# A change to a kernel

A Trainium2 kernel in Tile. Each change is traced through the code before it is run; then its result is given, and at the end why.

## The inputs

The reference program's inputs, by name, type and shape:

~~~text
x: float32 [3125, 256]
src: int32 [53125]
dst: int32 [53125]
edge_attr_3: float32 [53125, 3]
edge_type_8: int32 [53125]
L0_gnn_Wl1: float32 [256, 256]
L0_gnn_Wr1: float32 [256, 256]
L0_gnn_att1: float32 [4, 64]
L0_gnn_b1: float32 [256]
L0_gnn_Wl2: float32 [256, 256]
L0_gnn_Wr2: float32 [256, 256]
L0_gnn_att2: float32 [1, 256]
L0_gnn_b2: float32 [256]
L0_ffn_W_fx: float32 [256, 512]
L0_ffn_b_fx: float32 [512]
L0_ffn_W_x: float32 [256, 512]
L0_ffn_b_x: float32 [512]
L0_ffn_W_slice: float32 [64, 64]
L0_ffn_b_slice: float32 [64]
L0_ffn_W_q: float32 [64, 64]
L0_ffn_W_k: float32 [64, 64]
L0_ffn_W_v: float32 [64, 64]
L0_ffn_W_out: float32 [512, 256]
L0_ffn_b_out: float32 [256]
L0_ffn_temperature: float32 [1, 8, 1, 1]
L1_gnn_weight: float32 [8, 256, 256]
L1_gnn_h_bias: float32 [256]
L1_gnn_loop_weight: float32 [256, 256]
L1_ffn_W_gat: float32 [256, 16]
L1_ffn_att_src: float32 [4, 4]
L1_ffn_att_dst: float32 [4, 4]
L1_ffn_b_gat: float32 [16]
L1_ffn_ln_gamma: float32 [16]
L1_ffn_ln_beta: float32 [16]
L1_ffn_W1: float32 [4, 256, 512]
L1_ffn_b1: float32 [4, 512]
L1_ffn_W2: float32 [4, 512, 256]
L1_ffn_b2: float32 [4, 256]
L1_ffn_edge_index: int32 [2, 65536]
L2_gnn_W1: float32 [256, 256]
L2_gnn_b1: float32 [256]
L2_gnn_W2: float32 [256, 256]
L2_gnn_b2: float32 [256]
L2_ffn_router_w: float32 [32, 256]
L2_ffn_router_b: float32 [32]
L2_ffn_W1: float32 [32, 256, 64]
L2_ffn_b1: float32 [32, 64]
L2_ffn_W2: float32 [32, 64, 256]
L2_ffn_b2: float32 [32, 256]
L3_gnn_W: float32 [256, 256]
L3_gnn_a_src: float32 [8, 32]
L3_gnn_a_dst: float32 [8, 32]
L3_gnn_edge_W: float32 [256, 3]
L3_gnn_edge_b: float32 [256]
L3_gnn_bias: float32 [256]
L3_ffn_Wg: float32 [256, 8]
L3_ffn_bg: float32 [8]
L3_ffn_W1: float32 [8, 256, 1024]
L3_ffn_b1: float32 [8, 1024]
L3_ffn_W2: float32 [8, 1024, 256]
L3_ffn_b2: float32 [8, 256]
~~~

## The kernel

This version passes the check below. Parts that the changes do not touch are left out, as marked.

~~~python
import itertools
import math
from contextlib import ExitStack
from types import SimpleNamespace
import concourse.bass as bass
import concourse.tile as tile
from concourse import mybir
from concourse._compat import with_exitstack
from concourse.masks import make_identity
F32 = mybir.dt.float32
BF16 = mybir.dt.bfloat16
I32 = mybir.dt.int32
# ... lines 13 to 17 left out
P = 128
D = 256
KD = D // P
N = 3125
NT = (N + P - 1) // P
NP = NT * P
# ... lines 24 to 30 left out
CHUNKS = [(c, min(512, NP - c)) for c in range(0, NP, 512)]
def n_edge_tiles(n_edges):
    return (n_edges + NT * (P - 1)) // P
def parts(tc, a, k, X, XNT):
    nc = tc.nc
    dram, ident, ident_b, lane, ones = k.dram, k.ident, k.ident_b, k.lane, k.ones
# ... lines 37 to 44 left out
    def spread(ap, shape):
        return ap[:, :, None].to_broadcast(shape)
    def root(pool, v, shape, least, name):
        s = pool.tile(shape, F32, name=name + "_s")
        nc.scalar.activation(s, v, AF.Sqrt)
        r = pool.tile(shape, F32, name=name + "_r")
        root_from(s, v, r, least)
        return r
# ... lines 53 to 60 left out
        with tc.tile_pool(name="tp", bufs=4, space=PSUM) as tp:
# ... lines 62 to 70 left out
        with tc.tile_pool(name="ln", bufs=1) as lp:
# ... lines 72 to 110 left out
        nc.vector.tensor_scalar(past, d_i, float(N), None, op0=ALU.is_ge)
# ... lines 112 to 121 left out
        before = sp.tile([P, P], F32, name="before")
# ... lines 123 to 140 left out
        nc.vector.tensor_scalar(pos, w_f, float(NT), DROPPED, op0=ALU.is_ge, op1=ALU.mult)
# ... lines 142 to 151 left out
        nc.gpsimd.iota(tile_no, pattern=[[1, TW]], base=0, channel_multiplier=0,
                       allow_small_or_imprecise_dtypes=True)
# ... lines 154 to 178 left out
        with tc.tile_pool(name=name + "_k", bufs=1) as kp:
# ... lines 180 to 186 left out
        src, dst = a["L1_ffn_edge_index"][0], a["L1_ffn_edge_index"][1]
        with tc.tile_pool(name="route_p", bufs=1) as sp, tc.tile_pool(name="route_w", bufs=2) as sw, \
# ... lines 189 to 211 left out
    def gather(pool, table, width, idx, name="g"):
        g = pool.tile([P, width], F32, name=name)
        gather.last = nc.gpsimd.indirect_dma_start(out=g, out_offset=None, in_=table,
                                                  in_offset=bass.IndirectOffsetOnAxis(ap=idx, axis=0))
        return g
    def one_hot(pool, rec, t):
        oh = pool.tile([P, P], F32, name="oh")
# ... lines 219 to 221 left out
        nc.vector.scalar_tensor_tensor(out_, in_, 0.2, in_, op0=ALU.mult, op1=ALU.max)
    def softmax_edges(T, rec, win, table, width, H, C1, dst_feat, dst_w, logits, M, O, psum,
# ... lines 224 to 226 left out
        with tc.tile_pool(name="eg", bufs=LAG * STEPS + 2) as eg, \
                tc.tile_pool(name="ew", bufs=LAG * STEPS) as ew:
# ... lines 229 to 231 left out
            def steps(t):
# ... lines 233 to 255 left out
                pb = psum.tile([P, H, P], F32, name="pb", bufs=2 if nb == 1 else 1)
# ... lines 257 to 286 left out
                if H == 1:
                    last = nc.vector.scalar_tensor_tensor(ob, ob, ex[:, 1:2], ag, op0=ALU.mult, op1=ALU.add)
# ... lines 289 to 297 left out
    def sum_edges(T, rec, win, table, idx_word, acc, width, count=False):
        with tc.tile_pool(name="sg", bufs=6) as sg, tc.tile_pool(name="sw", bufs=3) as sw, \
# ... lines 300 to 302 left out
            for t in range(T):
# ... lines 304 to 306 left out
                g = gather(sg, table, width, rec_i[:, t, idx_word : idx_word + 1])
                oh = one_hot(sw, rec, t)
                ps = sps.tile([P, width + int(count)], F32, name="sum_ps")
                nc.tensor.matmul(ps[:, :width], oh, g, start=True, stop=True)
                if count:
                    nc.tensor.matmul(ps[:, width : width + 1], oh, ones[:, 0:1], start=True, stop=True)
# ... lines 313 to 348 stand in the diff
        st = pool.tile([E, NP], F32, name=name)
        with tc.tile_pool(name="rt", bufs=2, space=PSUM) as rp:
            for c, n in CHUNKS:
                ps = rp.tile([E, 512], F32, name="rt_ps")
                for i in range(n // P):
                    nc.tensor.transpose(ps[:, i * P : (i + 1) * P], s[:, c // P + i, :], ident)
                nc.vector.tensor_copy(st[:, c : c + n], ps[:, :n])
        return st
    def moe(E, F, gates, w1, b1, w2, b2):
        FC = F // P
        with tc.tile_pool(name="mw", bufs=2) as mw, tc.tile_pool(name="mc", bufs=1) as mc:
            b1_sb = mc.tile([P, E, FC], F32, name="b1_sb")
# ... lines 361 to 364 left out
            with tc.tile_pool(name="mps", bufs=3, space=PSUM) as mps, tc.tile_pool(name="mh", bufs=2) as mh:
# ... lines 366 to 369 left out
                for e in range(E):
# ... lines 371 to 374 left out
                    for c, n in CHUNKS:
                        ht = mh.tile([P, FC, 512], F32, name="ht")
# ... lines 377 to 390 left out
    def gatv2(wl, wr, att, H, rec, win, T, O):
        C = D // H
        table = dram.tile([NP, H * (C + 1)], F32, name=f"gat{H}")
        with tc.tile_pool(name="gp", bufs=1) as gp:
# ... lines 395 to 399 left out
            M = gp.tile([P, NT, H], F32, name="M")
            nc.vector.memset(O[:, :, :, C : C + 1], 1.0)
            att_v = att_r.rearrange("p (h c) -> p h c", h=H)
            def score(m, into):
                nc.vector.tensor_mul(m, m, att_v)
                nc.vector.tensor_reduce(into, m, AX.X, ALU.add)
            with tc.tile_pool(name="gw", bufs=2) as gw, tc.tile_pool(name="gps", bufs=2, space=PSUM) as gps:
# ... lines 407 to 427 left out
        with tc.tile_pool(name="l0", bufs=1) as lp, tc.tile_pool(name="l0w", bufs=2) as lw:
# ... lines 429 to 445 left out
        with tc.tile_pool(name="l0", bufs=1) as lp, tc.tile_pool(name="l0w", bufs=2) as lw:
# ... lines 447 to 455 left out
    def layer_slices():
        H, C, INNER = 8, 64, 512
        PR = H // 2
        with tc.tile_pool(name="sc", bufs=1) as sc, tc.tile_pool(name="sk", bufs=2) as sk:
# ... lines 460 to 527 left out
            at = sc.tile([P, PR, C], F32, name="at")
            vs = sc.tile([P, PR, P], F32, name="vs")
            with tc.tile_pool(name="atp", bufs=1, space=PSUM) as atp:
                for c in range(PR):
                    tb = sk.tile([P, P], F32, name="tb")
# ... lines 533 to 562 left out
                for c in range(PR):
                    tb = sk.tile([P, P], F32, name="tb")
# ... lines 565 to 591 left out
    def layer_rgcn(rec, win, T, deg):
        R = 8
        layernorm()
        table = dram.tile([R * NP, D], F32, name="rel")
        with tc.tile_pool(name="rc", bufs=1) as rc, tc.tile_pool(name="rw", bufs=2) as rw:
# ... lines 597 to 604 left out
            with tc.tile_pool(name="rps", bufs=4, space=PSUM) as rps:
                for t in range(NT):
                    hx = rw.tile([P, R, D], F32, name="hx")
                    for r in range(0, R, 2):
# ... lines 609 to 611 left out
                        if r % 4:
                            nc.scalar.copy(dst_, ps)
# ... lines 614 to 618 left out
                    node_matmul(ps, t, wl, slice(0, D))
                    nc.scalar.copy(acc[:, t, :D], ps)
            sum_edges(T, rec, win, table, 2, acc, D, count=True)
            nc.vector.tensor_scalar_add(deg, acc[:, :, D], 1.0)
            for t in range(NT):
# ... lines 624 to 656 stand in the diff
        WID = H * (C + 1) + H
        layernorm()
        table = dram.tile([NP, WID], F32, name="gmoe")
        with tc.tile_pool(name="gc", bufs=1) as gc:
            wg = kxn(a["L1_ffn_W_gat"], HC, gc, "wg")
            rows = {k: row(a["L1_ffn_" + k], HC, gc, k)
                    for k in ("att_src", "att_dst", "b_gat", "ln_gamma", "ln_beta")}
            S = [P, NT, HC]
            def all_nodes(k):
                return rows[k][:, None, :].to_broadcast(S)
            hg = gc.tile(S, F32, name="hg")
# ... lines 668 to 672 left out
            O = gc.tile([P, NT, H, C + 1], F32, name="O")
            nc.vector.memset(O[:, :, :, C : C + 1], 1.0)
            nc.vector.tensor_copy(O[:, :, :, :C], hg.rearrange("p t (h c) -> p t h c", h=H))
            tb = gc.tile([P, NT, WID], F32, name="tb")
            nc.vector.tensor_copy(tb[:, :, : H * (C + 1)], O.rearrange("p t h c -> p t (h c)"))
            tmp = gc.tile(S, F32, name="tmp")
# ... lines 679 to 684 left out
            M = gc.tile([P, NT, H], F32, name="M")
# ... lines 686 to 694 left out
            gates = gat_gates(gc, O, hg, tmp, rows)
            moe(4, 512, gates, a["L1_ffn_W1"], a["L1_ffn_b1"], a["L1_ffn_W2"], a["L1_ffn_b2"])
    def layer_gcn(rec, win, T, deg):
        with tc.tile_pool(name="nc_", bufs=1) as cp, tc.tile_pool(name="ncw", bufs=2) as cw:
# ... lines 699 to 733 left out
    def layer_switch():
        E, H = 32, 64
        PR = E // 2
        with tc.tile_pool(name="wc", bufs=1) as wc:
# ... lines 738 to 751 left out
            with tc.tile_pool(name="wr", bufs=1) as wr:
# ... lines 753 to 763 left out
            with tc.tile_pool(name="wps", bufs=3, space=PSUM) as wps, tc.tile_pool(name="wh", bufs=2) as wh:
                for c, n in CHUNKS:
                    ht = wh.tile([P, PR, 512], F32, name="hts")
# ... lines 767 to 783 left out
        H, C = 8, 32
# ... lines 785 to 787 left out
        with tc.tile_pool(name="ac", bufs=1) as ac:
# ... lines 789 to 796 left out
            O = ac.tile([P, NT, H, C + 1], F32, name="O")
# ... lines 798 to 843 left out
        E = 8
        with tc.tile_pool(name="fc", bufs=1) as fc:
# ... lines 846 to 858 left out
    with tc.tile_pool(name="gconst", bufs=1) as const:
# ... lines 860 to 881 left out
        with tc.tile_pool(name="rtp", bufs=1) as rtp:
# ... lines 883 to 891 left out
E = 53125
# ... lines 893 to 912 left out
KS = profile()
# ... lines 914 to 916 left out
BATCH = 5
# ... lines 918 to 924 left out
KR = [n - 1 for n in KS]
OFFR = [sum(KR[:g]) for g in range(NT)]
TOTR = sum(KR)
# ... lines 928 to 932 left out
def gather(nc, out_, table, idx):
    return nc.gpsimd.indirect_dma_start(out=out_, out_offset=None, in_=table, in_offset=index(idx))
def scatter(tc, group, table, idx, in_, **bounds):
    s = tc.nc.gpsimd.indirect_dma_start(out=table, out_offset=index(idx), in_=in_, in_offset=None, **bounds)
    tc.declare_no_dep(s.ins, group=group, reason="each node has a row of its own")
    tc.add_to_no_dep_group(group, s.ins)
def pipeline(tc, seq, bufs, lead, fetch, steps, tail, beside=None, pace=2):
    at = SimpleNamespace(fetched=0, step=0, live=0, tails=[])
    n = len(seq)
    def turn():
        for _ in range(2):
            if at.fetched < n and at.live < bufs and at.fetched <= at.step + lead:
                fetch(*seq[at.fetched])
                at.fetched += 1
                at.live += 1
        ended = None
        if at.step < at.fetched or at.fetched == n:
            for j, step in enumerate(steps):
                i = at.step - j
                if 0 <= i < n:
                    done = step(*seq[i])
                    if j == len(steps) - 1:
                        at.live -= done or 0
                        if seq[i][3]:
                            ended = tail(seq[i][0])
            at.step += 1
        for t in list(at.tails):
            done = next(t, None)
            if done is None:
                at.tails.remove(t)
            else:
                at.live -= done
        if ended:
            at.tails.append(ended)
        if beside:
            for _ in range(pace):
                next(beside, None)
# ... lines 970 to 1000 left out
    nc.gpsimd.iota(cls_f, pattern=[[1, DC]], base=0, channel_multiplier=0, allow_small_or_imprecise_dtypes=True)
    before = pool.tile([P, P], F32, name="before")
# ... lines 1003 to 1007 left out
    S = [R, DC, M]
    oh = pool.tile(S, F32, name="oh0")
# ... lines 1010 to 1050 left out
        for _ in range(4):
# ... lines 1052 to 1062 left out
    nc.gpsimd.iota(u, pattern=[[0, RJ // P], [1, P]], base=0, channel_multiplier=0)
# ... lines 1064 to 1066 left out
    nc.vector.tensor_scalar(here, d_i, float(N), None, op0=ALU.is_lt)
# ... lines 1068 to 1094 left out
    nc, dram, ident, ones = tc.nc, k.dram, k.ident, k.ones
# ... lines 1096 to 1100 left out
    with tc.tile_pool(name="pr", bufs=1) as pr, tc.tile_pool(name="prw", bufs=3) as prw, \
# ... lines 1102 to 1112 left out
        nc.gpsimd.iota(n_f, pattern=[[P, NT]], base=0, channel_multiplier=1,
                       allow_small_or_imprecise_dtypes=True)
# ... lines 1115 to 1128 left out
        S = pr.tile([P, NT + 1], F32, name="S")
# ... lines 1130 to 1134 left out
                rows = prw.tile([P, EJ], I32, name="rows", bufs=6)
# ... lines 1136 to 1149 left out
        nc.vector.tensor_scalar(real, n_f, float(N), None, op0=ALU.is_lt)
# ... lines 1151 to 1158 left out
        for _ in by_degree(tc, k, pr, lambda n: prp.tile([P, P], F32, name="s_ps", bufs=2)[:, :n], "perm", cls,
                           NP, KS, (n_f, S[:, :NT], deg), k.perm_d, bad[:, 0:1]):
# ... lines 1161 to 1178 left out
        at = pr.tile([EP, EJ, 3], F32, name="attr")
# ... lines 1180 to 1215 left out
def quick(ctx: ExitStack, tc: tile.TileContext, a: dict, out: bass.AP, k):
    nc, dram, ident, ones = tc.nc, k.dram, k.ident, k.ones
# ... lines 1218 to 1230 left out
    nc.gpsimd.iota(slot, pattern=[[1, KS[0]]], base=0, channel_multiplier=0,
                   allow_small_or_imprecise_dtypes=True)
# ... lines 1233 to 1235 left out
    def pid(g):
        return PRi[:, g, 0:1]
    def table_of(name, width, rows=NP + 1):
# ... lines 1239 to 1244 left out
        ps = psum.tile([P, KD, P], F32, name="tps", bufs=2)
# ... lines 1246 to 1248 left out
    def norm_pieces(pool, psum, gs, into=None, then=()):
# ... lines 1250 to 1252 left out
        var, s_, r = (pool.tile([P, n], F32, name="ln_" + k_) for k_ in ("var", "s", "r"))
# ... lines 1254 to 1275 left out
    def normed(pool, psum, gs, into=None):
        for _ in norm_pieces(pool, psum, gs, into):
# ... lines 1278 to 1282 left out
    def cleared(tin):
        r = tin.shape[0] // P
        for i in range(0, r, 8):
            n = min(8, r - i)
            nc.sync.dma_start(tin[i * P : (i + n) * P, :].rearrange("(r p) d -> p r d", p=P),
                              zeros[:, None, :].to_broadcast([P, n, D]))
            yield 0
    SWE, SWH = 32, 64
    sw_T, sw_in, sw_out = token_tables("sw", 1, SWE, P)
    E3, F3, R3 = 8, 1024, 2 * P
    FC3 = F3 // P
    T3, top_in, top_out = token_tables("top", 2, E3, R3)
    def expert_places(pool, psum, ohs, n_exp, rows, T, pos_i):
        M = NT * len(ohs)
        S = [P, n_exp, M]
        oh = pool.tile(S, F32, name="pl_oh")
# ... lines 1299 to 1303 left out
        before = pool.tile([P, P], F32, name="pl_before")
# ... lines 1305 to 1321 left out
        base = pool.tile([P, n_exp], F32, name="pl_base")
# ... lines 1323 to 1332 left out
        nc.gpsimd.iota(tile_no, pattern=[[1, TW]], base=0, channel_multiplier=0,
                       allow_small_or_imprecise_dtypes=True)
# ... lines 1335 to 1346 left out
    def in_turns(T, steps, beside=None, pace=None):
        with tc.manual_schedule():
            for s in range(T + max(d for _, d in steps)):
                for step, d in steps[::-1]:
                    if 0 <= s - d < T:
                        step(s - d)
                if beside:
                    for _ in range(pace(s)):
                        next(beside, None)
            if beside:
                for _ in beside:
                    pass
    def chunks(g, own=0):
        n = KS[g] + own
        return [(c, min(C4, n - c)) for c in range(0, n, C4)]
    def all_chunks(own=0):
        return [(g, c, n, c + n == KS[g] + own) for g in range(NT) for c, n in chunks(g, own)]
    def weigh(pool, psum, g, L, H, tiles, own=0):
# ... lines 1365 to 1375 left out
        den = pool.tile([P, H], F32, name="den")
# ... lines 1377 to 1405 left out
    def gat(H, table, own_rows, att, gp, mp, sp, psum, opened, finish, beside=None):
        W = D + H
        st = {}
        def fetch(g, c, n, last):
# ... lines 1410 to 1416 left out
        def own(g, c, n, last):
# ... lines 1418 to 1427 left out
        def score(g, c, n, last):
# ... lines 1429 to 1438 left out
    def plain_sum(table, idx, gp, psum, start, tail, beside=None):
        accs, tiles = {}, {}
        def fetch(g, c, n, last):
# ... lines 1442 to 1444 left out
        def add(g, c, n, last):
# ... lines 1446 to 1449 left out
            for s in range(n):
                nc.tensor.matmul(accs[g], ident, t[:, s, :], start=False, stop=(last and s == n - 1))
            return 1
        pipeline(tc, all_chunks(), 12, 8, fetch, (add,), lambda g: tail(g, accs.pop(g)), beside, 4)
    adj = dram.tile([NT, P, NT * P], BF16, name="adj")
    TILES, at = [], 0
    for g in range(NT):
        w = min(10, P // KS[g])
        n = -(-P // w)
        if at % P + n > P:
            at = -(-at // P) * P
        TILES.append((w, n, at))
        at += n
    TB = -(-at // P)
# ... lines 1464 to 1470 stand in the diff
            nc.gpsimd.iota(firsts[:, g, :], pattern=[[w, NJ]], base=w, channel_multiplier=0,
                           allow_small_or_imprecise_dtypes=True)
        j_f = pool.tile([P, 1], F32, name="ep_j")
# ... lines 1474 to 1483 stand in the diff
        pb = pool.tile([P, 2, TOT], F32, name="ep_pb")
        nc.vector.tensor_single_scalar(part, src, P - 1, op=ALU.bitwise_and)
        nc.vector.tensor_copy(pb[:, 0, :], part)
# ... lines 1487 to 1498 stand in the diff
            e = w * KS[g]
            full, rest = P // w, P % w * KS[g]
            rows = slots_of(g).rearrange("(s m) -> s m", s=2)
            r = at % P
            nc.sync.dma_start(W[r : r + full, at // P, :, :e],
                              rows[:, : full * e].rearrange("s (i e) -> i s e", e=e))
            if rest:
                nc.sync.dma_start(W[r + full : r + n, at // P, :, :rest],
                                  rows[:, full * e :].rearrange("s (i e) -> i s e", i=1))
        columns = wp.tile([P, 256], BF16, name="em_c")
# ... lines 1509 to 1553 stand in the diff
    csr_d = dram.tile([RQ * R2W + 48, 1], I32, name="csr_d")
    perm2_d = dram.tile([NP, 4], F32, name="perm2_d")
    def route_lists(pool, psum):
        keys = pool.tile([P, RJ + P], F32, name="rl_k")
# ... lines 1558 to 1565 left out
        at = keys[:, :P].bitcast(mybir.dt.uint32)
# ... lines 1567 to 1572 left out
        base = keys[:, 3 * P : 3 * P + 1]
        nc.gpsimd.iota(base, pattern=[[0, 1]], base=1, channel_multiplier=R1S, allow_small_or_imprecise_dtypes=True)
        nc.vector.tensor_scalar(at_f[:, :RQ], at_f[:, :RQ], base, None, op0=ALU.add)
        yield 0
        ps = psum.tile([P, W1], F32, name="lr", bufs=2)[:RQ, : 2 * P]
# ... lines 1578 to 1583 left out
    def route_pieces(pool):
        pieces = pool.tile([RQ, 2, P], I32, name="rp_at")
        nc.sync.dma_start(pieces, pieces_d)
        G = pool.tile([RQ, P, RC], F32, name="rp_g")
# ... lines 1588 to 1590 left out
    def route_merge(pool, psum, pieces, G):
        Gi = G.bitcast(I32)
        S = [RQ, P, RC]
# ... lines 1594 to 1613 left out
        ps = psum(2)
        nc.tensor.matmul(ps, ones, count, start=True, stop=True)
# ... lines 1616 to 1620 left out
        nc.gpsimd.iota(local, pattern=[[0, 1]], base=2 - 3400 + 24, channel_multiplier=25,
                       allow_small_or_imprecise_dtypes=True)
# ... lines 1623 to 1768 left out
    with tc.tile_pool(name="rt", bufs=1) as rt_pool:
# ... lines 1770 to 1776 left out
        with tc.tile_pool(name="sc", bufs=1) as sc:
# ... lines 1778 to 1899 left out
            with tc.tile_pool(name="sop", bufs=2, space=PSUM) as sop, tc.tile_pool(name="sk", bufs=2) as sk:
# ... lines 1901 to 1915 left out
                def rel_rows(g):
                    hx = sk.tile([P, 8 * D], F32, name="hx")
                    for r in range(0, 8, 2):
                        ps = sop.tile([P, 2 * D], F32, name="hx_ps")
                        f.node_matmul(ps, g, w, slice(r * D, (r + 2) * D))
                        if r % 4:
                            nc.scalar.copy(hx[:, r * D : (r + 2) * D], ps)
                        else:
                            nc.vector.tensor_copy(hx[:, r * D : (r + 2) * D], ps)
                    scatter(tc, "rel", rel_n, pid(g), hx)
# ... lines 1926 to 1928 left out
                    normed(sk, sop, gs)
                    for g in gs:
                        rel_rows(g)
        H, C = 4, 4
# ... lines 1933 to 1938 stand in the diff
            hb = f.row(a["L1_gnn_h_bias"], D, wp, "h_bias")
            wg = f.kxn(a["L1_ffn_W_gat"], HC, wp, "wg")
            at_r = wp.tile([P, 2, HC], F32, name="at_r")
            for i, n in enumerate(("att_src", "att_dst")):
                ap = a["L1_ffn_" + n]
                nc.sync.dma_start(at_r[:, i, :], bass.AP(tensor=ap.tensor, offset=ap.offset, ap=[[0, P], [1, HC]]))
# ... lines 1945 to 1947 left out
            def tail(g, acc):
                nc.vector.scalar_tensor_tensor(X[:, g, :], acc, 0.5 ** 0.5, X[:, g, :], op0=ALU.mult, op1=ALU.add)
                nc.vector.tensor_add(X[:, g, :], X[:, g, :], hb)
                if g % BATCH < BATCH - 1:
                    return
                yield 0
                gs = range(g - BATCH + 1, g + 1)
                yield from norm_pieces(sp, psum, gs)
                tbs = []
                for g_ in gs:
                    ps = psum.tile([P, HC], F32, name="hg_ps", bufs=2)
                    f.node_matmul(ps, g_, wg, slice(0, HC))
# ... lines 1960 to 1965 stand in the diff
                    nc.vector.tensor_reduce(tb[:, H * (C + 1) : H * (C + 3)],
                                            m.rearrange("p s (h c) -> p (s h) c", h=H), AX.X, ALU.add)
                    tbs.append(tb)
                    yield 0
                yield 0
                yield 0
                for g_, tb in zip(gs, tbs):
                    scatter(tc, "gm", gm, pid(g_), tb)
                    yield 0
            merge = route_merge(wp, lambda n: psum.tile([P, P], F32, name="m_ps")[:, :n], pieces, G)
            plain_sum(rel, relz, gp, psum, loop, tail, merge)
            for _ in merge:
                pass
# ... lines 1979 to 1992 stand in the diff
            own[g] = sp.tile([P, GW], F32, name="own", bufs=4)
            gather(nc, own[g], gm, PR2i[:, g, 0:1])
        def fetch(g):
            t = tiles[g] = gp.tile([P, KR[g] + 1, GW], F32, name="gt")
            for i in range(KR[g]):
                gather(nc, t[:, i, :], gm, recs2[:, OFFR[g] + i : OFFR[g] + i + 1])
# ... lines 1999 to 2004 stand in the diff
            nc.vector.tensor_add(L, t[:, :, H * (C + 1) : H * (C + 2)],
                                 own[g][:, None, H * (C + 2) : H * (C + 3)].to_broadcast([P, K + 1, H]))
            f.leaky(L, L)
            nc.vector.tensor_add(L[:, :K, :], L[:, :K, :], pen2[:, :, None].to_broadcast([P, K, H]))
            mx = sp.tile([P, H], F32, name="mx")
            nc.vector.tensor_reduce(mx, L.rearrange("p k h -> p h k"), AX.X, ALU.max)
            nc.vector.tensor_sub(L, L, mx[:, None, :].to_broadcast([P, K + 1, H]))
            nc.scalar.activation(L, L, AF.Exp)
        def add(g):
            K, t, L = KR[g], tiles.pop(g), Ls.pop(g)
            tv = t[:, :, : H * (C + 1)].rearrange("p k (h c) -> p k h c", h=H)
# ... lines 2016 to 2028 stand in the diff
        tb = gc.tile([P, NT, GW], F32, name="tbn")
        nc.sync.dma_start(tb, gm.rearrange("(t p) w -> p t w", p=P))
        O = gc.tile([P, NT, H, C + 1], F32, name="O")
        nc.vector.tensor_copy(O.rearrange("p t h c -> p t (h c)"), tb[:, :, : H * (C + 1)])
        AD = gc.tile([P, NT, H], F32, name="AD")
        nc.vector.tensor_copy(AD, tb[:, :, H * (C + 2) : H * (C + 3)])
        M = gc.tile([P, NT, H], F32, name="M")
        nc.vector.tensor_add(M, tb[:, :, H * (C + 1) : H * (C + 2)], AD)
# ... lines 2037 to 2040 left out
            f.leaky(l, l)
            return l
        with tc.tile_pool(name="gpe", bufs=1, space=PSUM) as gpe:
            f.softmax_edges(T, rec, win, gm, GW, H, C + 1, AD, H, logits, M, O, gpe)
# ... lines 2045 to 2058 stand in the diff
            w2 = pool.tile([P, FC, D], F32, name="x_w2")
            nc.sync.dma_start(w2, a["L1_ffn_W2"][e].rearrange("(f p) d -> p f d", p=P))
# ... lines 2061 to 2114 stand in the diff
        with tc.tile_pool(name="gc", bufs=1) as gc, tc.tile_pool(name="gx", bufs=2) as xp, \
                tc.tile_pool(name="gxp", bufs=1, space=PSUM) as psum:
            for _ in beside_gates(xp, gc, psum):
# ... lines 2118 to 2125 stand in the diff
            for e in range(4):
                nc.vector.scalar_tensor_tensor(X[:, g, :], y[:, e, :], gates[:, g, e : e + 1], X[:, g, :],
                                               op0=ALU.mult, op1=ALU.add)
    xnp = ctx.enter_context(tc.tile_pool(name="xnp", bufs=1))
    XNH = xnp.tile([P, NT, D + 8], F32, name="XN")
# ... lines 2131 to 2133 left out
    rs = dram.tile([SWE, SWH + 1, D + 1], F32, name="rs")
# ... lines 2135 to 2138 left out
    with tc.tile_pool(name="ng", bufs=3) as gp, tc.tile_pool(name="ns", bufs=3) as sp, \
            tc.tile_pool(name="nw", bufs=1) as wp, tc.tile_pool(name="nps", bufs=1, space=PSUM) as psum:
        rw = f.kxn(a["L2_ffn_router_w"], SWE, wp, "rws")
        rb = f.row(a["L2_ffn_router_b"], SWE, wp, "rbs")
        own = wp.tile([P, NT, D], F32, name="own")
        ws = [f.kxn(a[f"L2_gnn_W{i}"], D, wp, f"w{i}") for i in (1, 2)]
# ... lines 2145 to 2152 left out
        def edge_sum(table, tail):
            for gs in batches():
                b = slice(gs[0], gs[-1] + 1)
                F = sp.tile([P, BATCH, D], F32, name="F", bufs=2)
# ... lines 2157 to 2161 left out
            for g in range(NT):
                A = gp.tile([P, NT, P], BF16, name="adj_g")
# ... lines 2164 to 2174 left out
                s_ = sp.tile([P, D], F32, name="sum")
# ... lines 2176 to 2276 left out
        def hidden(j):
            ps = wps.tile([SWH, P], F32, name="wh_ps")
            for c in range(KD):
                nc.tensor.matmul(ps, ld[j][1][:, c, :], xt[j][:, c, :], start=(c == 0), stop=(c == KD - 1))
            xt.pop(j)
            ht[j] = hts[j % 3]
            nc.scalar.activation(ht[j][:SWH, :], ps, AF.Relu, bias=ld[j][2][:SWH, D:])
# ... lines 2284 to 2547 left out
~~~

## The check

Each version is built for the chip and then run in the instruction-level simulator with its race detector on. The run must end, and the outputs must be finite and agree with the reference within bounds. A version can fail by a data race, a semaphore race, a deadlock, NaN or inf, wrong values, a read of memory that it has not written, or a refusal by the build. The simulator fills memory that was never written with NaN and refuses most reads of bytes that still belong to an earlier tile. Tile gives a tile its slot at its first write; tiles of one tag take their slots in the order in which the code first writes them, while other ready work may be reordered; a deadlock over slots is found when the kernel is built.

## Change 1, to the kernel above

~~~diff
--- before.py
+++ after.py
@@ -313,36 +313,37 @@
                 ab = acc[:, bass.ds(bd, 1), :].rearrange("p a w -> p (a w)")
                 last_v.append(nc.vector.tensor_add(ab, ab, ps))
     def first_of(pool, s, best, iota_e, E, name):
-        oh = pool.tile([P, NT, E], F32, name=name)
-        at = pool.tile([P, NT], F32, name=name + "_at")
-        nc.vector.tensor_tensor(oh, s, spread(best, [P, NT, E]), ALU.not_equal)
+        oh = pool.tile([P, s.shape[1], E], F32, name=name)
+        at = pool.tile([P, s.shape[1]], F32, name=name + "_at")
+        nc.vector.tensor_tensor(oh, s, spread(best, [P, s.shape[1], E]), ALU.not_equal)
         nc.vector.scalar_tensor_tensor(oh, oh, 1000.0, iota_e, op0=ALU.mult, op1=ALU.add)
         nc.vector.tensor_reduce(at, oh, AX.X, ALU.min)
-        nc.vector.tensor_tensor(oh, iota_e, spread(at, [P, NT, E]), ALU.is_equal)
+        nc.vector.tensor_tensor(oh, iota_e, spread(at, [P, s.shape[1], E]), ALU.is_equal)
         return oh
     def places(pool, E):
         iota_e = pool.tile([P, NT, E], F32, name="iota_e")
         nc.gpsimd.iota(iota_e, pattern=[[0, NT], [1, E]], base=0, channel_multiplier=0,
                        allow_small_or_imprecise_dtypes=True)
         return iota_e
-    def top2_gates(pool, s, E):
-        iota_e = places(pool, E)
-        m1 = pool.tile([P, NT], F32, name="m1")
+    def top2_gates(pool, s, E, iota_e=None):
+        n = s.shape[1]
+        iota_e = places(pool, E) if iota_e is None else iota_e
+        m1 = pool.tile([P, n], F32, name="m1")
         nc.vector.tensor_reduce(m1, s, AX.X, ALU.max)
         o1 = first_of(pool, s, m1, iota_e, E, "o1")
         nc.vector.scalar_tensor_tensor(s, o1, -BIG, s, op0=ALU.mult, op1=ALU.add)
-        m2 = pool.tile([P, NT], F32, name="m2")
+        m2 = pool.tile([P, n], F32, name="m2")
         nc.vector.tensor_reduce(m2, s, AX.X, ALU.max)
         o2 = first_of(pool, s, m2, iota_e, E, "o2")
-        e2 = pool.tile([P, NT], F32, name="e2")
+        e2 = pool.tile([P, n], F32, name="e2")
         nc.vector.tensor_sub(e2, m2, m1)
         nc.scalar.activation(e2, e2, AF.Exp)
-        w1 = pool.tile([P, NT], F32, name="w1")
+        w1 = pool.tile([P, n], F32, name="w1")
         nc.vector.tensor_scalar_add(w1, e2, 1.0)
         nc.vector.reciprocal(w1, w1)
         nc.vector.tensor_mul(e2, e2, w1)
-        nc.vector.tensor_mul(o1, o1, spread(w1, [P, NT, E]))
-        nc.vector.tensor_mul(o2, o2, spread(e2, [P, NT, E]))
+        nc.vector.tensor_mul(o1, o1, spread(w1, [P, n, E]))
+        nc.vector.tensor_mul(o2, o2, spread(e2, [P, n, E]))
         nc.vector.tensor_add(o1, o1, o2)
         return o1
     def rows_t(pool, s, E, name):
@@ -624,33 +625,33 @@
                 nc.vector.scalar_tensor_tensor(X[:, t, :], acc[:, t, :D], 0.5 ** 0.5, X[:, t, :],
                                                op0=ALU.mult, op1=ALU.add)
                 nc.vector.tensor_add(X[:, t, :], X[:, t, :], hb)
-    def gat_gates(gc, O, hg, tmp, rows):
+    def gat_gates(gc, O, hg, tmp, rows, iota_e=None):
         H, C = 4, 4
-        HC = H * C
-        S = [P, NT, HC]
+        HC, n = H * C, O.shape[1]
+        S = [P, n, HC]
         def all_nodes(k):
             return rows[k][:, None, :].to_broadcast(S)
-        den = gc.tile([P, NT, H], F32, name="den")
+        den = gc.tile([P, n, H], F32, name="den")
         nc.vector.tensor_scalar_add(den, O[:, :, :, C], 1e-16)
         nc.vector.reciprocal(den, den)
         for h in range(H):
-            nc.vector.tensor_mul(hg[:, :, h * C : (h + 1) * C], O[:, :, h, :C], spread(den[:, :, h], [P, NT, C]))
+            nc.vector.tensor_mul(hg[:, :, h * C : (h + 1) * C], O[:, :, h, :C], spread(den[:, :, h], [P, n, C]))
         nc.vector.tensor_add(hg, hg, all_nodes("b_gat"))
-        mu = gc.tile([P, NT], F32, name="mu")
+        mu = gc.tile([P, n], F32, name="mu")
         nc.vector.tensor_reduce(mu, hg, AX.X, ALU.add)
         nc.vector.tensor_scalar(mu, mu, 1.0 / HC, None, op0=ALU.mult)
         nc.vector.tensor_sub(hg, hg, spread(mu, S))
         nc.vector.tensor_mul(tmp, hg, hg)
         nc.vector.tensor_reduce(mu, tmp, AX.X, ALU.add)
         nc.vector.tensor_scalar(mu, mu, 1.0 / HC, 1e-5, op0=ALU.mult, op1=ALU.add)
-        r = root(gc, mu, [P, NT], 1e-12, "gln")
+        r = root(gc, mu, [P, n], 1e-12, "gln")
         nc.vector.tensor_mul(hg, hg, spread(r, S))
         nc.vector.tensor_mul(hg, hg, all_nodes("ln_gamma"))
         nc.vector.tensor_add(hg, hg, all_nodes("ln_beta"))
-        sc = gc.tile([P, NT, C], F32, name="sc")
+        sc = gc.tile([P, n, C], F32, name="sc")
         nc.vector.tensor_reduce(sc, hg.rearrange("p t (h c) -> p t c h", h=H), AX.X, ALU.add)
         nc.vector.tensor_scalar(sc, sc, 1.0 / H, None, op0=ALU.mult)
-        return top2_gates(gc, sc, C)
+        return top2_gates(gc, sc, C, iota_e)
     def layer_gat_moe(rec, win, T):
         H, C = 4, 4
         HC = H * C
@@ -1464,7 +1465,8 @@
     slots_d = dram.tile([2 * P * TOT], F32, name="slots_d")
     def slots_of(g):
         return slots_d[2 * P * OFF[g] : 2 * P * OFF[g + 1] if g + 1 < NT else 2 * P * TOT]
-    def edge_places(pool):
+    t_at = q.tile([P, NT], F32, name="t_at")
+    with tc.tile_pool(name="ep", bufs=1) as pool:
         NJ = max(n for _, n, _ in TILES)
         firsts = pool.tile([P, NT, NJ], F32, name="ep_first")
         for g, (w, _, _) in enumerate(TILES):
@@ -1474,10 +1476,11 @@
         nc.gpsimd.iota(j_f, pattern=[[0, 1]], base=0, channel_multiplier=1, allow_small_or_imprecise_dtypes=True)
         past = pool.tile([P, NT, NJ], F32, name="ep_past")
         nc.vector.tensor_scalar(past, firsts, j_f, None, op0=ALU.is_le)
-        t = pool.tile([P, NT], F32, name="ep_t")
+        t = t_at
         nc.vector.tensor_reduce(t, past, AX.X, ALU.add)
         nc.vector.scalar_tensor_tensor(t, t, -1.0, firsts[:, :, 0], op0=ALU.mult, op1=ALU.mult)
         nc.vector.tensor_scalar(t, t, j_f, None, op0=ALU.add)
+    def edge_places(pool):
         src = pool.tile([P, TOT], I32, name="ep_s")
         nc.vector.tensor_copy(src, recs_i[:, :, 0])
         part = pool.tile([P, TOT], I32, name="ep_p")
@@ -1487,12 +1490,12 @@
         nc.vector.tensor_single_scalar(src, src, 7, op=ALU.logical_shift_right)
         for g, (w, _, _) in enumerate(TILES):
             o = slice(OFF[g], OFF[g] + KS[g])
-            nc.vector.tensor_scalar(pb[:, 1, o], src[:, o], float(w), t[:, g : g + 1], op0=ALU.mult, op1=ALU.add)
+            nc.vector.tensor_scalar(pb[:, 1, o], src[:, o], float(w), t_at[:, g : g + 1], op0=ALU.mult, op1=ALU.add)
         nc.vector.scalar_tensor_tensor(pb[:, 1, :], pen, -512.0 / BIG, pb[:, 1, :], op0=ALU.mult, op1=ALU.add)
         for g in range(NT):
             o = slice(OFF[g], OFF[g] + KS[g])
             nc.sync.dma_start(slots_of(g).rearrange("(s p k) -> p s k", s=2, p=P), pb[:, :, o])
-    def edge_matrix(pool, wp, psum):
+    def edge_columns(wp, psum):
         W = wp.tile([P, TB, 2, P], F32, name="em_w")
         nc.vector.memset(W, 512.0)
         for g, (w, n, at) in enumerate(TILES):
@@ -1509,45 +1512,39 @@
         nc.gpsimd.iota(columns, pattern=[[1, 256]], base=0, channel_multiplier=0,
                        allow_small_or_imprecise_dtypes=True)
         cols = wp.tile([P, TB, 2, P], BF16, name="em_cols")
-        yield 0
-        yield 0
-        for b in range(TB):
-            ps = psum.tile([P, 2, 256], F32, name="em_ps", bufs=2)
-            for s in range(2):
-                nc.tensor.transpose(ps[:, s, :P], W[:, b, s, :], ident)
-            nc.scalar.copy(cols[:, b, :, :], ps[:, :, :P])
-        yield 0
-        hots = {}
-        def one_hots(g):
-            w, n, at = TILES[g]
-            e, z = w * KS[g], w * NT
-            part = pool.tile([e, n, P], BF16, name="em_p")
-            block = pool.tile([e, n, z], BF16, name="em_b")
-            m = slice(at % P, at % P + n)
-            for t, s, c in ((part, 0, P), (block, 1, z)):
-                nc.vector.tensor_tensor(t, columns[:e, None, :c].to_broadcast([e, n, c]),
-                                        cols[:e, at // P, s, m][:, :, None].to_broadcast([e, n, c]), ALU.is_equal)
-            hots[g] = part, block
-        def blocks(g):
-            w, n, _ = TILES[g]
-            z = w * NT
-            part, block = hots.pop(g)
-            A = pool.tile([P, NT, P], BF16, name="em_a")
-            for i in range(0, n, 2):
-                ps = psum.tile([P, 2, 256], F32, name="em_ps", bufs=2)
-                for j in range(min(2, n - i)):
-                    nc.tensor.matmul(ps[:, j, :z], part[:, i + j, :], block[:, i + j, :], start=True, stop=True)
-                    t0 = (i + j) * w
-                    c = min(w, P - t0)
-                    nc.scalar.copy(A[:, :, t0 : t0 + c], ps[:, j, :z].rearrange("p (b t) -> p b t", t=w)[:, :, :c])
-            hots[g] = A
-        for g in range(NT + 2):
-            if g < NT:
-                one_hots(g)
-            if 0 <= g - 1 < NT:
-                blocks(g - 1)
-            if 0 <= g - 2 < NT:
-                nc.sync.dma_start(adj[g - 2], hots.pop(g - 2).rearrange("p b j -> p (b j)"))
+        def turn():
+            for b in range(TB):
+                ps = psum.tile([P, 2, 256], F32, name="em_ps", bufs=3)
+                for s in range(2):
+                    nc.tensor.transpose(ps[:, s, :P], W[:, b, s, :], ident)
+                nc.scalar.copy(cols[:, b, :, :], ps[:, :, :P])
+        return cols, columns, turn
+    def one_hots(pool, cols, columns, g):
+        w, n, at = TILES[g]
+        e, z = w * KS[g], w * NT
+        part = pool.tile([e, n, P], BF16, name="em_p")
+        block = pool.tile([e, n, z], BF16, name="em_b")
+        m = slice(at % P, at % P + n)
+        for t, s, c in ((part, 0, P), (block, 1, z)):
+            nc.vector.tensor_tensor(t, columns[:e, None, :c].to_broadcast([e, n, c]),
+                                    cols[:e, at // P, s, m][:, :, None].to_broadcast([e, n, c]), ALU.is_equal)
+        return part, block
+    def edge_blocks(psum, g, part, block, A):
+        w, n, _ = TILES[g]
+        z = w * NT
+        for i in range(0, n, 2):
+            ps = psum.tile([P, 2, 256], F32, name="em_ps", bufs=3)
+            m = min(2, n - i)
+            for j in range(m):
+                nc.tensor.matmul(ps[:, j, :z], part[:, i + j, :], block[:, i + j, :], start=True, stop=True)
+            t0 = i * w
+            by_tile = ps[:, :m, :z].rearrange("p i (b t) -> p b i t", t=w)
+            if t0 + m * w <= P:
+                nc.scalar.copy(A[:, :, t0 : t0 + m * w].rearrange("p b (i t) -> p b i t", t=w), by_tile)
+            else:
+                for j in range(m):
+                    c = min(w, P - t0 - j * w)
+                    nc.scalar.copy(A[:, :, t0 + j * w : t0 + j * w + c], by_tile[:, :, j, :c])
             yield 0
     sorted1 = dram.tile([P, R1S], F32, name="sorted1")
     pieces_d = dram.tile([RQ, 2, P], I32, name="pieces_d")
@@ -1933,6 +1930,8 @@
         HC = H * C
         GW = 32
         gm = dram.tile([NP, GW], F32, name="gm")
+        place = rt_pool.tile([P, NT], I32, name="place")
+        nc.gpsimd.iota(place, pattern=[[1, NT]], base=0, channel_multiplier=NT)
         with tc.tile_pool(name="rg", bufs=12) as gp, tc.tile_pool(name="rs", bufs=2) as sp, \
                 tc.tile_pool(name="rc", bufs=1) as wp, tc.tile_pool(name="rcp", bufs=1, space=PSUM) as psum:
             wl = f.kxn(a["L1_gnn_loop_weight"], D, wp, "w_loop")
@@ -1960,6 +1959,7 @@
                     tb = sp.tile([P, GW], F32, name="tb", bufs=2 * BATCH)
                     tv = tb[:, : H * (C + 1)].rearrange("p (h c) -> p h c", h=H)
                     nc.vector.memset(tb, 1.0)
+                    nc.vector.tensor_copy(tb.bitcast(I32)[:, H * (C + 3) : H * (C + 3) + 1], place[:, g_ : g_ + 1])
                     nc.scalar.copy(tv[:, :, :C], ps.rearrange("p (h c) -> p h c", h=H))
                     m = sp.tile([P, 2, HC], F32, name="m2")
                     nc.vector.tensor_mul(m, ps[:, None, :].to_broadcast([P, 2, HC]), at_r)
@@ -1979,14 +1979,21 @@
     gd = dram.tile([NP, C], F32, name="gd")
     def gate_rows(gc):
         return {n: f.row(a["L1_ffn_" + n], HC, gc, n) for n in ("b_gat", "ln_gamma", "ln_beta")}
-    def gates_by_slots(gc, gp, sp, beside):
+    def gates_by_slots(gc, gp, sp, beside, pieces):
         rows = gate_rows(gc)
         PR2 = gc.tile([P, NT, 4], F32, name="PR2")
         nc.sync.dma_start(PR2, perm2_d.rearrange("(t p) w -> p t w", p=P))
         PR2i = PR2.bitcast(I32)
         recs2 = gc.tile([P, TOTR], I32, name="recs2")
         O = gc.tile([P, NT, H, C + 1], F32, name="O")
-        own, tiles, Ls = {}, {}, {}
+        own, tiles, Ls, gates = {}, {}, {}, {}
+        at = gc.tile([P, NT], I32, name="own_at")
+        hg = gc.tile([P, BATCH, HC], F32, name="hg")
+        tmp = gc.tile([P, BATCH, HC], F32, name="tmp")
+        iota_c = gc.tile([P, BATCH, C], F32, name="iota_c")
+        nc.gpsimd.iota(iota_c, pattern=[[0, BATCH], [1, C]], base=0, channel_multiplier=0,
+                       allow_small_or_imprecise_dtypes=True)
+        out_ = gc.tile([P, NT, C], F32, name="gates_o")
         def begin(g):
             o, K = OFFR[g], KR[g]
             gather(nc, recs2[:, o : o + K], csr_d, PR2i[:, g, 1:2])
@@ -1999,6 +2006,7 @@
             nc.scalar.copy(t[:, KR[g], :], own[g])
         def score(g):
             K, t = KR[g], tiles[g]
+            nc.vector.tensor_copy(at[:, g : g + 1], own[g].bitcast(I32)[:, H * (C + 3) : H * (C + 3) + 1])
             L = Ls[g] = sp.tile([P, K + 1, H], F32, name="L")
             pen2 = sp.tile([P, K], F32, name="pen2")
             nc.vector.tensor_scalar(pen2, slot[:, :K], PR2[:, g, 2:3], -BIG, op0=ALU.is_ge, op1=ALU.mult)
@@ -2016,13 +2024,20 @@
             nc.vector.tensor_mul(tv, tv, L[:, :, :, None].to_broadcast([P, K + 1, H, C + 1]))
             nc.vector.tensor_reduce(O[:, g, :, :].rearrange("p h c -> p (h c)"),
                                     t[:, :, : H * (C + 1)].rearrange("p k c -> p c k"), AX.X, ALU.add)
-        in_turns(NT, ((begin, 0), (fetch, 1), (score, 2), (add, 3)), beside,
-                     lambda s: 2 if s < 10 else 1)
-        hg = gc.tile([P, NT, HC], F32, name="hg")
-        tmp = gc.tile([P, NT, HC], F32, name="tmp")
-        gates = f.gat_gates(gc, O, hg, tmp, rows)
-        for g in range(NT):
-            scatter(tc, "gd", gd, PR2i[:, g, 0:1], gates[:, g, :])
+        def send(g):
+            scatter(tc, "gd", gd, at[:, g : g + 1], out_[:, g, :])
+        def close(g):
+            if g % BATCH == BATCH - 1:
+                b = slice(g - BATCH + 1, g + 1)
+                nc.vector.tensor_copy(out_[:, b, :], f.gat_gates(gc, O[:, b, :, :], hg, tmp, rows, iota_c))
+        def send_earlier(g):
+            if g < NT - 2 * BATCH:
+                send(g)
+        done = [-(-pieces * sum(KR[:s_ + 1]) * 21 // (20 * TOTR)) for s_ in range(NT)]
+        in_turns(NT, ((begin, 0), (fetch, 1), (score, 2), (add, 3), (close, 4), (send_earlier, 9)), beside,
+                 lambda s_: done[min(s_, NT - 1)] - (done[min(s_, NT) - 1] if s_ else 0))
+        for g in range(NT - 2 * BATCH, NT):
+            send(g)
     def gates_by_tiles(gc):
         rows = gate_rows(gc)
         rec, win, T = f.sort_edges("route", gc, *(a["L1_ffn_edge_index"][i] for i in range(2)), P, None)
@@ -2045,14 +2060,20 @@
         hg = gc.tile([P, NT, HC], F32, name="hg")
         tmp = gc.tile([P, NT, HC], F32, name="tmp")
         gates_n = f.gat_gates(gc, O, hg, tmp, rows)
-        nc.sync.dma_start(gd.rearrange("(t p) w -> p t w", p=P), gates_n)
+        gn = dram.tile([NP, C], F32, name="gn")
+        nc.sync.dma_start(gn.rearrange("(t p) w -> p t w", p=P), gates_n)
+        gates = gc.tile([P, NT, C], F32, name="gates_o")
+        for g in range(NT):
+            gather(nc, gates[:, g, :], gn, pid(g))
+        nc.sync.dma_start(gd.rearrange("(p t) w -> p t w", p=P), gates)
     each_d = dram.tile([4, NP, D], F32, name="each_d")
-    def experts(pool, wp, psum):
+    def beside_gates(pool, wp, psum):
         EX, F = 4, 512
         FC = F // P
         b1_sb = wp.tile([P, EX, FC], F32, name="x_b1")
         nc.sync.dma_start(b1_sb, a["L1_ffn_b1"].rearrange("e (f p) -> p e f", p=P))
-        ws, bs, hts, ys = {}, {}, {}, {}
+        ws, hts, os_, ys, hots, As = {}, {}, {}, {}, {}, {}
+        units = [(e, c0, n) for e in range(EX) for c0, n in CHUNKS]
         def load(e):
             w1 = pool.tile([P, KD, F], F32, name="x_w1")
             nc.sync.dma_start(w1, a["L1_ffn_W1"][e].rearrange("(k p) f -> p k f", p=P))
@@ -2061,54 +2082,75 @@
             b2 = pool.tile([P, D], F32, name="x_b2")
             nc.sync.dma_start(b2, a["L1_ffn_b2"][e : e + 1, :].to_broadcast([P, D]))
             ws[e] = w1, w2, b2
-        def hidden(e, c0, n):
-            ht = hts[e, c0] = pool.tile([P, FC, 512], F32, name="x_h")
+        def hidden(u):
+            e, c0, n = units[u]
+            ht = hts[u] = pool.tile([P, FC, 512], F32, name="x_h")
             for f_ in range(FC):
                 ps = psum.tile([P, 512], F32, name="x_ps", bufs=3)
                 for c in range(KD):
                     nc.tensor.matmul(ps[:, :n], ws[e][0][:, c, f_ * P : (f_ + 1) * P], XNT[:, c, c0 : c0 + n],
                                      start=(c == 0), stop=(c == KD - 1))
                 nc.scalar.activation(ht[:, f_, :n], ps[:, :n], AF.Gelu, bias=b1_sb[:, e, f_ : f_ + 1])
-        def back(e, c0, n):
-            ht = hts.pop((e, c0))
-            y = ys[e, c0] = pool.tile([P, 4, D], F32, name="x_y")
+                yield 0
+        def back(u):
+            e, c0, n = units[u]
+            ht = hts.pop(u)
             for i in range(0, n // P, 2):
                 z = min(2, n // P - i)
                 ps = psum.tile([P, 2, D], F32, name="x_o", bufs=2)
+                os_.setdefault(u, []).append((i, z, ps))
                 for j in range(z):
                     for f_ in range(FC):
                         nc.tensor.matmul(ps[:, j, :], ht[:, f_, (i + j) * P : (i + j + 1) * P], ws[e][1][:, f_, :],
                                          start=(f_ == 0), stop=(f_ == FC - 1))
-                nc.vector.tensor_add(y[:, i : i + z, :], ps[:, :z, :], ws[e][2][:, None, :].to_broadcast([P, z, D]))
-        def store(e, c0, n):
-            nc.sync.dma_start(each_d[e, c0 : c0 + n, :].rearrange("(i p) d -> p i d", p=P),
-                              ys.pop((e, c0))[:, : n // P, :])
-        units = [(e, c0, n) for e in range(EX) for c0, n in CHUNKS]
+                    yield 0
+        def biased(u):
+            y = ys[u] = pool.tile([P, 4, D], F32, name="x_y")
+            for i, z, ps in os_.pop(u):
+                nc.vector.tensor_add(y[:, i : i + z, :], ps[:, :z, :],
+                                     ws[units[u][0]][2][:, None, :].to_broadcast([P, z, D]))
+        def store(u):
+            e, c0, n = units[u]
+            nc.sync.dma_start(each_d[e, c0 : c0 + n, :].rearrange("(i p) d -> p i d", p=P), ys.pop(u)[:, : n // P, :])
         load(0)
-        yield 0
-        for i in range(len(units) + 2):
-            if i % len(CHUNKS) == 1 and i // len(CHUNKS) + 1 < EX:
+        cols, columns, turn = edge_columns(wp, psum)
+        clear = itertools.chain(cleared(sw_in), cleared(top_in))
+        U = len(units)
+        for i in range(U + 3):
+            if i % len(CHUNKS) == 2 and i // len(CHUNKS) + 1 < EX:
                 load(i // len(CHUNKS) + 1)
-            if i < len(units):
-                hidden(*units[i])
-            if 0 <= i - 1 < len(units):
-                back(*units[i - 1])
-            if 0 <= i - 2:
-                store(*units[i - 2])
+            if 0 <= i - 2 < U:
+                biased(i - 2)
+            if i == 2:
+                turn()
+            if 3 <= i < NT + 3:
+                hots[i - 3] = one_hots(pool, cols, columns, i - 3)
+            g = i - 4
+            products = iter(())
+            if 0 <= g < NT:
+                As[g] = pool.tile([P, NT, P], BF16, name="em_a")
+                products = edge_blocks(psum, g, *hots.pop(g), As[g])
+            work = [hidden(i)] if i < U else []
+            if 0 <= i - 1 < U:
+                work.append(back(i - 1))
+            for _ in itertools.chain(*work):
+                next(products, None)
+            for _ in products:
+                pass
+            if 0 <= i - 3 < U:
+                store(i - 3)
+            if 0 <= g - 1 < NT:
+                nc.sync.dma_start(adj[g - 1], As.pop(g - 1).rearrange("p b j -> p (b j)"))
+            next(clear, None)
             yield 0
-    def beside_gates(pool, wp, psum):
-        work = [edge_matrix(pool, wp, psum), experts(pool, wp, psum), cleared(sw_in), cleared(top_in)]
-        while work:
-            for w in list(work):
-                if next(w, None) is None:
-                    work.remove(w)
-            yield 0
+        for _ in clear:
+            pass
     v = nc.values_load(k.flag2[0:1, 0:1], min_val=0, max_val=1)
     with tc.If(v == 0) as c2:
         with tc.tile_pool(name="gc", bufs=1) as gc, tc.tile_pool(name="gq", bufs=4) as gp, \
                 tc.tile_pool(name="gr", bufs=2) as sp, tc.tile_pool(name="gx", bufs=2) as xp, \
                 tc.tile_pool(name="gxp", bufs=1, space=PSUM) as psum:
-            gates_by_slots(gc, gp, sp, beside_gates(xp, gc, psum))
+            gates_by_slots(gc, gp, sp, beside_gates(xp, gc, psum), 4 * len(CHUNKS) + 3)
     with c2.Else():
         with tc.tile_pool(name="gc", bufs=1) as gc:
             gates_by_tiles(gc)
@@ -2118,8 +2160,7 @@
                 pass
     with tc.tile_pool(name="ge", bufs=1) as gc, tc.tile_pool(name="gy", bufs=4) as gp:
         gates = gc.tile([P, NT, C], F32, name="gates")
-        for g in range(NT):
-            gather(nc, gates[:, g, :], gd, pid(g))
+        nc.sync.dma_start(gates, gd.rearrange("(p t) w -> p t w", p=P))
         for g in range(NT):
             y = gp.tile([P, 4, D], F32, name="y")
             nc.sync.dma_start(y, each_d[:, g * P : (g + 1) * P, :].rearrange("e p d -> p e d"))
~~~

### Trace

1. Hunks in order.
- `first_of`, `top2_gates`, `gat_gates`: `NT` becomes the operand's dim 1; optional `iota_e`.
- `t_at` [P,25] in `q`; its computation moves into a pool `ep`; `edge_places` reads `t_at`.
- `edge_matrix` splits into `edge_columns`, `one_hots`, `edge_blocks`; `em_ps` goes from 2 to 3 bufs; paired PSUM copies.
- `place` I32 [P,25] in `rt_pool`, copied into word 28 of `tb`, so into `gm`.
- `gates_by_slots`: gates per batch of 5, `own_at`, `gates_o`, `iota_c`, scatter into `gd` by place, new pace.
- `gates_by_tiles`: DRAM `gn`, gather by `pid`, plain store to `gd`.
- `beside_gates`: one loop; tags `x_w1/x_w2/x_b2`, `x_h`, `x_y`, `em_p/em_b/em_a` (2 bufs), `x_ps`, `x_o`, `em_ps`.
- Final `gates`: one DMA, `(p t) w`.

2. Constants. NT = 25, NP = 3200, `CHUNKS` = six of 512 and one of 128, so 7. U = 28, the loop makes 31 trips, and `pieces` = 4·7+3 = 31 agrees.

3. Does `gxp` fit PSUM? `x_ps` [P,512] fp32 is 2048 B × 3, `x_o` [P,2,256] is 2048 B × 2, `em_ps` is 2048 B × 3: 16384 B, eight banks. The Trainium skill, "PSUM — Partial Sum Buffer", gives eight banks of 2 KiB per partition, so the fit is exact. `gat_gates` allocates only from `gc`, and `gpe` closes before the `Else` copy of `gxp` opens. Whether an outer PSUM pool is open lies in lines left out; no printed line opens one around this block.

4. Does holding `x_o` until `biased` exhaust its two slots? `back(0)` runs at i=1 and takes two tiles (offsets 0 and 2). At i=2, `biased(0)` stands first in the trip and reads both; `back(1)` follows it. At i=7 `back(6)` has n=128 and takes one tile, read at i=8. `back(27)` runs at i=28, `biased(27)` at 29, `store(27)` at 30. Readers always precede the next writer.

5. The two-slot SBUF tags.
- Weights: `load(1)` at i=2, `load(2)` at i=9 into expert 0's slot. Expert 0's last uses are `hidden(6)` at 6, `back(6)` at 7, `biased(6)` at 8. `load(3)` at 16 follows `biased(13)` at 15. `hidden(7)`, `hidden(14)`, `hidden(21)` find `ws[e]` present.
- `x_h`: `hidden(i)` needs the slot of i−2, read by `back` in trip i−1.
- `x_y`: `biased(i-2)` needs the slot of unit i−4, stored in trip i−1.
- `em_p/em_b`: group i−3 takes the slot of group i−5, whose products were drained by `for _ in products` in trip i−1.
- `em_a`: `As[g]` at i=g+4 takes the slot of g−2, stored at i=g+3. `adj[24]` goes out at i=29, inside the 31 trips.
No tag needs a third slot.

6. Interleaved matmuls. `hidden` yields after its activation and `back` after `stop=(f_ == FC - 1)`, so `next(products)` lands between closed groups, and in another tile's bank. In `em_ps`, the `start=True` at j=1 clears written-bits only; the j=0 product is complete, nothing adds to it, and its data stays for the copy. `cols` is written by `turn()` at i=2 and first read by `one_hots` at i=3.

7. Paired copy indices. `by_tile[p,b,i,t]` = `ps[p,i,b·w+t]` and the destination is `A[p,b,t0+i·w+t]`, the same map as the old per-j copy. With w=10: z=250 ≤ 256, n=13. i=0 covers columns 0–19, i=10 covers 100–119, and i=12 has m=1 with 130 > 128, so c=8 covers 120–127. With w=4: n=32, the last pair ends at 128 and takes the paired path. All 128 columns are written before the `adj` store. ScalarE may read PSUM, and both patterns have partitions in dim 0 and three element dims after it.

8. Is word 28 free and carried intact? H(C+1)=20; `tv` covers 0–19, the reduce writes 20–27, `place` goes to 28 < GW=32, after `memset(tb, 1.0)`. `place[p,g]` = 25p+g ≤ 3199, exact in the int32 copy since VectorE integer values below 2^24 survive. Scatter and gather are same-dtype DMAs. `score` reads `own[g].bitcast(I32)`, not the ScalarE float copy in `t`; the arithmetic on `t` stops below column 24. As floats these bits are subnormals, not NaN. `own` has 4 bufs, written at step g and last read at g+2.

9. Does `gd` land where it is read? `tb` of group g, partition p, goes to `gm` row `pid(g)[p]` with place 25p+g. That node's gate is scattered to `gd[25p+g]`, and `(p t) w` loads it as `gates[p,g]`, next to `X[p,g]`. The old gather at `pid(g)` delivered the same value. The whole of `gd` is now read, which needs `perm2_d` word 0 to name all 3200 rows once; its construction is left out. The printed `by_degree(..., NP, ...)` call and the full read of `gm` in `gates_by_tiles` fit full coverage by `pid`. In `Else`, `gn` is written in node order, gathered by `pid(g)`, and stored `(p t)`, which matches.

10. Step timing in `in_turns`, s = 0..33. `add(4)` at s=7, `close(4)` at s=8, `send(0)` at s=9. `close(9)` at 13, `send(5)` at 14. `close(14)` at 18, `send(10)` at 19, `send(14)` at 23. `close(24)` at 28; sends 15–24 come after the loop. `own_at[:, g]` is written at g+2. Every send follows both writes.

11. Repeated `gat_gates` in the one-buffer pool `gc`. `den`, `mu`, `gln_*`, `sc`, `m1`, `o1`, `o1_at`, `m2`, `o2`, `o2_at`, `e2`, `w1` are distinct names, and differ from `own_at`, `gates_o`, `x_w1`. `o1` is copied into `out_` inside `close`, so each slot is released five steps before its next use. `hg` [P,5,16] is fully written by the four head products, `tmp` by `tensor_mul(tmp, hg, hg)`, and `iota_c` [P,5,4] matches `sc`.

12. Pace. At s=0 it is `done[0]`; from s=25 it is `done[24] - done[24]` = 0. `done[24]` = ⌈31·21/20⌉ = 33 exceeds 31, and `next(beside, None)` absorbs the excess. The 32nd call runs the closing `for _ in clear` loop, where nothing is left, and ends the generator.

13. `t_at`. It is written by the `tensor_reduce` and two updates at the top level, before any call of `edge_places`, and depends only on iotas. The definition of `q` is left out. The removed blocks held no hand-written waits; `gd`, `adj` and `each_d` remain tracked DRAM tiles. SBUF grows by a few hundred bytes per partition while `hg` and `tmp` shrink from 1600 to 320 B each.

14. Weighing. No printed line yields a fault. The open points rest on unseen lines: the exact eight-bank fit, the name `q`, and coverage by `perm2_d`. The riskiest new access is the scatter into `gd` through `at`, closed by `place` with `channel_multiplier=NT` matching `gd.rearrange("(p t) w -> p t w")`, and by `(close, 4), (send_earlier, 9)`. The version is expected to pass.

Verdict before the run: it passes the check (chance of passing: 74 in 100).

### Result

The version passed the check. It also gave the right result on a Trainium2 chip.

## Why change 1 passed

A near version read memory that it had not written, or went out of bounds:

~~~text
RuntimeError: Attempt to read data for sbuf tensor O_15075 (id: 1773) accessed memory that's potentially conflicting with
  - gt_8801 (line 1415, id: 1220)
  - rp_g_9460 (line 1584, id: 1316)
~~~

From that version to this one:

~~~diff
--- before.py
+++ after.py
@@ -2035,5 +2035,5 @@
                 send(g)
         done = [-(-pieces * sum(KR[:s_ + 1]) * 21 // (20 * TOTR)) for s_ in range(NT)]
-        in_turns(NT, ((begin, 0), (fetch, 1), (score, 2), (add, 3), (close, 3), (send_earlier, 9)), beside,
+        in_turns(NT, ((begin, 0), (fetch, 1), (score, 2), (add, 3), (close, 4), (send_earlier, 9)), beside,
                  lambda s_: done[min(s_, NT - 1)] - (done[min(s_, NT) - 1] if s_ else 0))
         for g in range(NT - 2 * BATCH, NT):
~~~

The tightest ordering is the new per-batch `close`. It hands `O[:, b, :, :]` to `gat_gates` for g = 4, 9, 14, 19, 24, and the last column of that slice is written by the `tensor_reduce` in `add(g)`.

The deciding rule comes from the code. `in_turns` walks `steps[::-1]`, so within one turn later-listed steps are written first. With `(add, 3), (close, 4)`, `add(4)` is written at s=7 and `close(4)` at s=8, so the read follows the write.

The near version had `(close, 3)`. At s=7, `close(4)` was written before `add(4)`, so `gat_gates` read `O[:, 4]` before anything had written it. Dependencies follow the written order, so no wait could cover that read. The message names `O_15075` and says its bytes conflict with the earlier tiles `gt_8801` and `rp_g_9460`. It does not name the reading instruction. That instruction is likely `tensor_scalar_add(den, O[:, :, :, C], 1e-16)`, the first read of `O` in `gat_gates`. On a chip the last group of each batch would be gated from stale bytes (not run).

The same reversal makes `(send_earlier, 9)` the smallest safe delay: `close(4)` at s=8 fills `out_`, and `send(0)` follows at s=9. A delay of 8 would put the send first (not run).

The trace in hindsight. The forecast was right. One detail of step 4 is false: at i=2 `load(1)` is written before `biased(0)`, so `biased(0)` does not stand first in the trip. It still precedes `back(1)`, so the step's conclusion holds.

Step 10 decided it: `add(4)` at s=7, `close(4)` at s=8, `send(0)` at s=9. It never stated that `steps[::-1]` makes these one-turn gaps necessary, and step 14 ranked the scatter into `gd` as the riskiest access, while the near version broke at the read of `O`.

Steps 3 (no outer PSUM pool), 9 (`perm2_d` covering 3200 rows) and 13 (`q`) rested on left-out lines. The build settles the eight-bank fit and `q`. The passing run settles coverage for the test's inputs, on the branch those inputs took.

To carry over. When a step is added to a delay-scheduled loop such as `in_turns`, check the order in which steps are written within one turn. Where the list is walked in reverse, a consumer listed after its producer must be written at least one turn later than the last write it reads.
